# A change to a kernel

A Trainium2 kernel in raw Bass. Each change is traced through the code before it is run; then its result is given, and at the end why.

## The inputs

The reference program's inputs, by name, type and shape:

~~~text
x: float32 [16, 128, 256]
ctx_2048: float32 [16, 128, 256]
L0_attn_wq: float32 [256, 256]
L0_attn_wk: float32 [256, 256]
L0_attn_wv: float32 [256, 256]
L0_attn_wo: float32 [256, 256]
L0_attn_bern_u: float32 [1, 16]
L0_ffn_router_w: float32 [32, 256]
L0_ffn_e_bias: float32 [32]
L0_ffn_W_gate: float32 [32, 256, 128]
L0_ffn_W_up: float32 [32, 256, 128]
L0_ffn_W_down: float32 [32, 128, 256]
L0_ffn_shared_gate: float32 [256, 256]
L0_ffn_shared_up: float32 [256, 256]
L0_ffn_shared_down: float32 [256, 256]
L1_attn_W_key: float32 [64, 256]
L1_attn_W_value: float32 [64, 256]
L1_attn_W_output: float32 [256, 64]
L1_attn_W_shift: float32 [256, 256]
L1_attn_gate: float32 [256]
L1_attn_time_decay: float32 [64]
L1_attn_time_first: float32 [64]
L1_attn_ln_gamma: float32 [256]
L1_attn_ln_beta: float32 [256]
L1_ffn_router_w: float32 [256, 8]
L1_ffn_gate_up_w: float32 [8, 256, 256]
L1_ffn_down_w: float32 [8, 128, 256]
L1_ffn_shared_gate_w: float32 [256, 128]
L1_ffn_shared_up_w: float32 [256, 128]
L1_ffn_shared_down_w: float32 [128, 256]
~~~

## The kernel

This version passes the check below. Parts that the changes do not touch are left out, as marked.

~~~python
from contextlib import ExitStack
import concourse.bass as bass
from concourse import mybir
F32 = mybir.dt.float32
I32 = mybir.dt.int32
U32 = mybir.dt.uint32
ALU = mybir.AluOpType
ACT = mybir.ActivationFunctionType
AX = mybir.AxisListType
NB, T, D = 16, 128, 256
KT = D // 128
EPS = 1e-5
# ... lines 13 to 74 left out
def await_count(eng, sem, count):
    if isinstance(count, int) and count <= 0:
        return
    eng.wait_ge(sem, count)
# ... lines 79 to 87 left out
    def did(self, ins):
        ins.then_inc(self.sem, 1)
        self.n += 1
    def sync(self, eng, but=0):
        await_count(eng, self.sem, self.base + self.n - but)
def buffer_uses(n, past=0):
    return lambda k, m: (n - k + past) // m + 1
def pipeline(eng, step, head, unroll, last_phase, count=None, per_step=0, total=NB,
             past=0, per_turn=None, begun=0, between=None):
# ... lines 97 to 114 left out
        count.base, count.n = base + turns * n0, 0
# ... lines 116 to 119 left out
def decoder_kernel(nc, A, out):
    with ExitStack() as ctx:
# ... lines 122 to 144 left out
        dve_chain, act_chain = Count(sem("dve_done")), Count(sem("act_done"))
# ... lines 146 to 229 left out
        scope.close()
        ctx.callback(scope.close)
        h_all = sb("h_all", [128, NB, D])
        m_hc = sb("m_hc", [128, 2, D])
        RING = 8
        wgu = sb("wgu", [128, EXS, KT, 2 * I0])
        wdn = sb("wdn", [128, EXS, D])
        m_wr = sb("m_wr", [128, KT, EX0])
        m_wgu = sb("m_wgu", [128, KT, 2 * SH0])
        m_wdn = sb("m_wdn", [128, KT, D])
        m_hT = sb("m_hT", [128, 2, KT, T])
        m_sig = sb("m_sig", [128, 2, SH0])
        m_hid = sb("m_hid", [128, 2, SH0])
        m_hidT = sb("m_hidT", [128, KT, T])
        m_bias = sb("m_bias", [128, EX0])
        RG = 4
        l_hT = h_all[:, :, :].rearrange("p (t b) c -> p t (b c)", t=KT).rearrange("p t (b c) -> p t b c", b=NB)
        r_score = sb("r_score", [128, 2, RG, EX0])
        r_own = sb("r_own", [128, RG, EX0])
        r_sc = sb("r_sc", [128, RG, EX0])
        r_hot = sb("r_hot", [128, RG, TOP0, EX0])
        r_t = sb("r_t", [128, RG, TOP0, EX0])
        r_g = [sb(f"r_g{i}", [128, RG, GROUPS]) for i in range(2)]
        r_pair = [sb(f"r_pair{i}", [128, RG, GROUPS, 2]) for i in range(2)]
# ... lines 254 to 260 stand in the diff
        r_chosen = sb("r_chosen", [128, RG, EX0])
        r_seen = sb("r_seen", [128, EX0])
        r_all = sb("r_all", [128, EX0])
        r_w = sb("r_w", [128, RG, TOP0])
        r_sum = sb("r_sum", [128, RG])
        r_k = [sb(f"r_k{i}", [128, RG, TOP0]) for i in range(3)]
        GB = 4
        both = sb("both", [128, NB * ROW + GB * TOP0 * D])
        rows = both[:, 0:NB * ROW].rearrange("p (b d) -> p b d", b=NB)
        g_y = both[:, NB * ROW:].rearrange("p (b k d) -> p b k d", b=GB, k=TOP0)
        m_slot = sb("m_slot", [128, NB, TOP0], U32)
        r_taken, m_logit_in_psum = (sem(x) for x in ("r_taken", "m_logit_in_psum"))
        XBUF = 4
        LOADS0, SENT0 = EX0 // 2 // XBUF, EX0 // 4
        GU = (1, 4)
        d_x = sb("d_x", [128, XBUF, ROW])
        d_xT = sb("d_xT", [128, 2, KT, CAP])
        d_sig = sb("d_sig", [CAP, I0])
        d_hid = sb("d_hid", [CAP, 2, I0])
        d_hidT = sb("d_hidT", [128, 2, CAP])
        YBUF = 8
        e_x = c_e[:, 1].rearrange("p a b c -> p (a b c)")[:, 0:2 * XBUF * ROW].rearrange("p (q a d) -> p q a d", q=XBUF, a=2)
        e_y = c_e[0:CAP, 0].rearrange("p a b c -> p (a b c)")[:, 0:YBUF * D].rearrange("p (a b) -> p a b", a=YBUF)
        d_own = sb("d_own", [CAP, 2, TOP0])
# ... lines 285 to 294 left out
        (m_h_ready, m_hT_in_psum, m_hT_ready, m_gu_in_psum, m_sig_ready, m_hid_ready, m_hidT_in_psum,
         m_hidT_ready, m_out_in_psum, m_s_ready, m_hot_ready, m_rank_in_psum, m_slot_ready, rows_sent) = (
            sem(x) for x in (
                "m_h_ready", "m_hT_in_psum", "m_hT_ready", "m_gu_in_psum", "m_sig_ready", "m_hid_ready",
                "m_hidT_in_psum", "m_hidT_ready", "m_out_in_psum", "m_s_ready", "m_hot_ready",
# ... lines 300 to 376 left out
        def stats(dve, count, b, ready=None, way=0):
# ... lines 378 to 381 left out
        def stats_part(dve, count, b, part, ready=None, way=0):
# ... lines 383 to 385 left out
            elif part == 1:
# ... lines 387 to 391 left out
        def pool_rstd(pool, b, done, stats_of=None, ready=None):
            await_count(pool, stats_of or stats_ready, done + b + 1)
# ... lines 394 to 478 left out
        def attn_scalar(act):
            nc.scalar.preload_act_table_set("natural_log_exp_and_others")
            count = act_chain
            def step(n, u, uses):
                p0, p1 = u % 2, (u - 1) % 2
                if live(n, 4):
                    await_count(act, a_o_in_psum, n - 5)
                    for q in range(4):
                        act.wait_ge(a_pT_in_psum, 4 * (n - 4) + q + 1)
                        nc.scalar.copy(a_pT[:, p0, 4 * q:4 * q + 4, :].rearrange("p h c -> p (h c)"),
                                       bank[0:NK0, 4 + q, :]).then_inc(a_pT_ready, 1)
                if live(n, 2):
                    act.wait_ge(a_qkT_in_psum, n - 1)
                    await_count(act, a_s_in_psum, n - 3)
                    nc.scalar.copy(a_qT[:, p0].rearrange("p t c -> p (t c)"),
                                   bank[:, 3, 0:KT * T]).then_inc(a_qT_ready, 1)
                if live(n, 0):
# ... lines 496 to 498 left out
                    nc.scalar.copy(a_hT[:, p0], src).then_inc(a_hT_ready, 1)
                    nc.scalar.copy(a_hTk[:, p0, :, 0:SINK], src[:, :, 0:SINK]).then_inc(a_hT_ready, 1)
                    nc.scalar.copy(a_hTk[:, p0, :, SINK:NK0], src[:, :, REC0:T]).then_inc(a_hT_ready, 1)
# ... lines 502 to 505 left out
                if live(n, 1):
                    act.wait_ge(a_qkv_in_psum, n)
                    await_count(act, a_vp_ready, 2 * (n - VBUF))
                    nc.scalar.copy(a_v[:, (u - 1) % VBUF, :], bank[0:NK0, 2, 0:D]).then_inc(a_v_ready, 1)
# ... lines 510 to 517 left out
        def attn_vector(dve):
            count = dve_chain
            def step(n, u, uses):
# ... lines 521 to 583 left out
                if live(n, 1):
# ... lines 585 to 589 left out
                    half = HD0 // 2
                    for c, s in ((0, half), (half, 0)):
                        count.did(nc.vector.tensor_tensor(
                            rot[:, :, c:c + half], raw[:, :, s:s + half],
                            rope_sin[:, c:c + half].unsqueeze(1).to_broadcast([128, heads, half]),
# ... lines 595 to 647 left out
        def weigh(pe, b, par, den, pv):
            for half in range(2):
                for j in range(4):
                    w = half_ones[:, par, :] if den else c_vT[:, b % 2, half, 2 * j + par, :]
                    mm = nc.tensor.matmul(
                        bank[32 * j:32 * j + 32, pv, den * D:den * D + D], w,
                        c_e[:, b % 2, par, j, half * D:half * D + D],
                        start=(par == 0 and den == 0 and half == 0), stop=(par == 1 and half == 1),
                        tile_position=(0, 32 * j), skip_group_check=True)
            return mm
        def cross0_tensor(pe, done):
            S = cross
            def scores(t, par):
                pe.wait_ge(S["k_ready"], 2 * t + 1 + par)
                pe.wait_ge(S["qm_ready"], 2 * t + 1 + par)
                for mh in range(2):
                    for j in range(4):
                        if mh == 0:
                            if par == 0 and j < 2:
                                await_count(pe, S["max_ready"], HX * (t - 1) + 7 + j)
                            elif par == 0:
                                await_count(pe, S["e_ready"], HX * (t - 3) + 5 + j - 2)
                            elif j < 2:
# ... lines 671 to 678 left out
                        if mh == 1:
                            mm.then_inc(S["s_in_psum"], 1)
            def scores_T(t, par):
                b = t - 2
                if par == 0:
                    pe.wait_ge(S["q1_ready"], b + 1)
                for half in range(2):
                    for j in range(4):
                        if half == 0:
                            if par == 0 and j < 2:
                                await_count(pe, S["e_ready"], HX * (b - 1) + 7 + j)
                            elif par == 0:
                                await_count(pe, S["max_ready"], min(HX * t + 1 + j - 2, HX * NB))
                            elif j < 2:
                                await_count(pe, S["e_ready"], HX * b + 3 + j)
                            else:
                                await_count(pe, S["max_ready"], min(HX * t + 5 + j - 2, HX * NB))
                        mm = nc.tensor.matmul(
                            bank[:, ring0(t, 4 + 8 * par + j), half * D:half * D + D],
                            head_rows(c_k[:, b % 4, par, half * 128:half * 128 + 128], j),
                            head_rows(c_q1[:, b % 2, par, :], j), start=True, stop=True,
                            tile_position=(32 * j, 0))
                        if half == 1:
                            mm.then_inc(S["sT_in_psum"], 1)
# ... lines 703 to 709 stand in the diff
                            bank[:, 3, par * D + mh * 128:par * D + mh * 128 + 128],
                            c_max[:, t % 2, par, mh, :], ident)
                mm.then_inc(S["mT_in_psum"], 1)
            pe.wait_ge(a_pT_ready, 4 * NB)
            pe.wait_ge(a_qk_ready, NB)
# ... lines 715 to 725 stand in the diff
                    pe.wait_ge(S["vT_ready"], 2 * (t - 2))
                    pe.wait_ge(S["e_ready"], HX * (t - 3) + 4)
                    if t == 3:
# ... lines 729 to 744 stand in the diff
                    pe.wait_ge(S["e_ready"], HX * (t - 3) + 8)
                    weigh(pe, t - 3, 1, 0, 0)
# ... lines 747 to 756 stand in the diff
                if j == 0:
                    await_count(act, cross["pv_done"], c - 1)
                nc.scalar.activation(c_e[:, b % 2, par, j, :], bank[:, banks[j], :], ACT.Exp,
                                     scale=scale).then_inc(cross["e_ready"], 1)
        def inverse_log(act, c, pv):
            act.wait_ge(cross["pv_done"], c + 1)
            await_count(act, cross["att_ready"], c)
            act_chain.did(nc.scalar.activation(c_inv[:, :], bank[:, pv, D:2 * D], ACT.Ln))
        def inverse(act):
            act_chain.sync(act)
# ... lines 767 to 773 stand in the diff
                    act.wait_ge(S["mT_in_psum"], t)
                    await_count(act, S["q1_ready"], t - 1)
                    nc.scalar.copy(c_mx[:, :], bank[:, 3, :]).then_inc(S["mx_ready"], 1)
                if 4 <= t < NB + 4:
                    inverse(act)
                if t == 2:
                    act.wait_ge(slots_zero, 16 * 9)
                if 2 <= t < NB + 2:
# ... lines 782 to 796 stand in the diff
        def attend(dve, b, c, pv, done):
            dve.wait_ge(cross["inv_ready"], c + 1)
            await_count(dve, x_ready, done + b)
            nc.vector.tensor_tensor(c_att[:, :], bank[:, pv, 0:D], c_inv[:, :],
                                    ALU.mult).then_inc(cross["att_ready"], 1)
        def cross0_vector(dve, done):
            S, count = cross, dve_chain
            def row_max(t, par, j):
                dve.wait_ge(S["s_in_psum"], HX * t + 4 * par + j + 1)
                if par == 0 and j == 0:
                    dve.wait_ge(pad_ready, 3)
                    await_count(dve, S["mT_in_psum"], t - 1)
                at = parity_rows(par, j)
                nc.vector.tensor_reduce(
                    c_max[:, t % 2, par, :, at:at + 1],
# ... lines 812 to 818 stand in the diff
                        if t < NB:
                            row_max(t, par, j)
                        if b >= 0 and par == 0 and j == 1:
                            attend(dve, b, b, 0, done)
                        if b >= 0 and par == 1 and j < 3:
                            if j == 0:
                                dve.wait_ge(x_ready, done + b + 1)
                            else:
                                count.sync(dve)
                            stats_part(dve, count, b, j)
# ... lines 829 to 839 stand in the diff
            hold(pool)
            pick = c_vT_in[:, b % 2].rearrange("p a (j o c) -> p a j o c", o=2, c=DX)
            for odd in range(2):
                nc.gpsimd.tensor_copy(
                    c_vT[:, b % 2].rearrange("p a (j o) c -> p a j o c", o=2)[
                        :, :, :, odd, DX * odd:DX * odd + DX],
                    pick[:, :, :, odd, :]).then_inc(cross["vT_ready"], 1)
        def residual(pool, b, c):
            pool.wait_ge(cross["att_ready"], c + 1)
            nc.gpsimd.tensor_tensor(x_sb[:, b, :], c_att[:, :], x_sb[:, b, :], ALU.add).then_inc(x_ready, 1)
        def cross0_prepare(pool, b):
            S, count = cross, pool_chain
            if b == 0:
                pool.wait_ge(const_loaded, 16)
            pool.wait_ge(S["ctx_in"][b % 2], 16 * (b // 2 + 1))
            await_count(pool, S["sT_in_psum"], HX * (b - 3))
            for par in range(2):
                nc.gpsimd.tensor_scalar(
                    c_k[:, b % 4, par, :], c_ctx[:, b % 2, :], table("parity")[:, par:par + 1],
                    table("one_row")[:, par:par + 1], ALU.mult, ALU.add).then_inc(S["k_ready"], 1)
            pool.wait_ge(rstd_ready, NB + b + 1)
            count.did(nc.gpsimd.tensor_tensor(c_rm[:, b % 2, :], rstd[:, b:b + 1].to_broadcast([128, 2]),
                                              table("parity"), ALU.mult))
# ... lines 863 to 866 left out
            await_count(pool, S["s_in_psum"], HX * (b - 1))
            await_count(pool, S["q1_ready"], b - 1)
            for par in range(2):
                nc.gpsimd.tensor_scalar(
                    c_qm[:, b % 2, par, :], x_sb[:, b, :], c_rm[:, b % 2, par:par + 1],
                    c_nm[:, b % 2, par:par + 1], ALU.mult, ALU.add).then_inc(S["qm_ready"], 1)
        def cross0_gpsimd(pool, rdone):
            S = cross
            for t in range(NB + 5):
                if 1 <= t <= NB:
                    pool.wait_ge(S["mx_ready"], t)
                    pool.wait_ge(S["qm_ready"], 2 * t)
                    await_count(pool, S["sT_in_psum"], HX * (t - 2))
                    nc.gpsimd.tensor_tensor(
                        c_q1[:, (t - 1) % 2].rearrange("p o m -> p (o m)"),
                        c_qm[:, (t - 1) % 2].rearrange("p o m -> p (o m)"), c_mx[:, :],
                        ALU.subtract).then_inc(S["q1_ready"], 1)
                if 4 <= t < NB + 4:
                    residual(pool, t - 4, t - 4)
                if 2 <= t + 1 < NB:
                    cross0_prepare(pool, t + 1)
                if 2 <= t < NB + 2:
                    weights_padded(pool, t - 2, t - 2)
# ... lines 890 to 904 stand in the diff
            nc.gpsimd.tensor_scalar(rows[:, b, 0:D], x_sb[:, b, :], moments[:, b, 0:1], rstd[:, b:b + 1],
                                    ALU.subtract, ALU.mult).then_inc(m_h_ready, 1)
        def load_context(sp, b, c, used):
            S = cross
            await_count(sp, *used)
            sp.dma_start(c_ctx[:, b % 2, :], A["context"][b]).then_inc(S["ctx_in"][b % 2], 16)
        def load_contextT(sp, b, c):
            S = cross
            await_count(sp, S["vT_ready"], 2 * (c - 1))
            sp.dma_start(c_vT_in[:, b % 2],
                         A["contextT"][b].rearrange("(a p) t -> p a t", p=128)).then_inc(S["vT_in"][b % 2], 16)
        def cross0_sync(sp):
            for t in range(NB + 1):
                if t < NB:
                    load_context(sp, t, t, (cross["k_ready"], 2 * (t - 1)))
                if t >= 1:
                    load_contextT(sp, t - 1, t - 1)
                if t == 1:
                    sp.wait_ge(x_ready, NB)
                    load_router_inputs(sp)
                if t == 3:
                    zero_slots(sp)
                if t == 4:
# ... lines 928 to 931 left out
        def cross1_tensor(pe, done):
            S = cross
            def scores_T(t, par):
# ... lines 935 to 938 left out
                for half in range(2):
                    for j in range(4):
                        if half == 0:
                            if par == 0 and j == 1:
                                pe.wait_ge(S["ss_ready"], min(t, NB))
                            elif par == 0:
                                if b:
                                    pe.wait_ge(S["e_ready"], HX * (c - 1) + (4 if j == 0 else 3 + j))
                            elif j == 0:
# ... lines 948 to 951 left out
                        mm = nc.tensor.matmul(
                            bank[:, ring1(t, 5 * par + j), half * D:half * D + D],
                            head_rows(c_kn[:, b % 2, half * 128:half * 128 + 128], j),
                            head_rows(c_qn[:, b % 2, par, :], j), start=True, stop=True,
                            tile_position=(32 * j, 0))
                        if half == 1:
# ... lines 958 to 963 left out
            for t in range(NB + 9):
# ... lines 965 to 974 left out
                if 3 <= t < NB + 3:
                    pe.wait_ge(S["vT_ready"], 2 * (NB + t - 2))
                    pe.wait_ge(S["e_ready"], HX * (NB + t - 3) + 4)
                    if t == 3:
                        pe.wait_ge(x_ready, done)
# ... lines 980 to 997 left out
            for g in range(NB // RG):
                shared_down(pe, g, done + NB)
                if g + 2 < NB // RG:
                    shared_gate_up(pe, g + 2)
        def cross1_scalar(act):
            S, count = cross, act_chain
            for t in range(NB + 9):
                if t == NB + 4:
                    nc.scalar.preload_act_table(ACT.Sigmoid)
# ... lines 1007 to 1031 left out
        def cross1_vector(dve, done, rdone):
# ... lines 1033 to 1035 left out
            for t in range(NB + LG + 8):
# ... lines 1037 to 1045 left out
                if b >= 0:
                    attend(dve, b, NB + b, 4, done)
# ... lines 1048 to 1062 left out
                if b >= 0:
                    dve.wait_ge(x_ready, done + b + 1)
# ... lines 1065 to 1091 left out
                    nc.gpsimd.tensor_tensor(c_sq[:, D:2 * D], c_ctx[:, t % 2, :], c_ctx[:, t % 2, :],
                                            ALU.mult).then_inc(S["sqc_ready"], 1)
                    pool.wait_ge(S["h_ready"], t + 1)
                    pool.wait_ge(S["sqc_ready"], t + 1)
                    nc.gpsimd.tensor_tensor(c_sq[:, 0:D], c_h[:, t % 2, :], c_h[:, t % 2, :],
                                            ALU.mult).then_inc(S["sq_ready"], 1)
                if 4 <= t < NB + 4:
                    residual(pool, t - 4, NB + t - 4)
                if 2 <= t < NB + 2:
                    weights_padded(pool, t - 2, NB + t - 2)
                if 5 <= t < NB + 5:
                    pool_rstd(pool, t - 5, rdone + NB)
                if t == LG + 9:
                    pool.wait_ge(back_to_ready, 2)
                    pool.wait_ge(slots_zero, 16 * 14)
                if t >= LG + 9:
                    send_rows(pool, t - LG - 9)
        def cross1_sync(sp):
            for t in range(NB + 1):
                if t < NB:
                    load_context(sp, t, NB + t, (cross["unit_ready"], 3 * (t - 1)))
                if t >= 1:
                    load_contextT(sp, t - 1, NB + t - 1)
        def turn_rows0(pe, t, r):
# ... lines 1116 to 1122 stand in the diff
        def route_logits0(pe, r):
            if r == 0:
                pe.wait_ge(m_w_loaded, 16 * 4)
            pe.wait_ge(m_hT_ready, r + 1)
            for i in range(KT):
                mm = nc.tensor.matmul(bank[:, 3, D:D + EX0], l_hT[:, i, r, :], m_wr[:, i, :],
# ... lines 1129 to 1139 stand in the diff
                                 r_chosen[:, b:b + 1, :].to_broadcast([128, RG - 1 - b, EX0]),
                                 start=False, stop=False)
            nc.tensor.matmul(m_ranks, ones, r_seen[:, :].unsqueeze(1).to_broadcast([128, RG, EX0]),
                             start=False, stop=True).then_inc(m_rank_in_psum, 1)
        def gate_up0(pe, i):
            g, c = i // 2, i % 2
            pe.wait_ge(m_hT_ready, RG * g + RG)
            await_count(pe, m_hid_ready, i - 1)
            for up in range(2):
                for k in range(KT):
                    mm = nc.tensor.matmul(bank[:, 4 + 2 * c + up, :],
                                          m_wgu[:, k, up * SH0 + c * 128:up * SH0 + c * 128 + 128],
                                          l_hT[:, k, RG * g:RG * g + RG, :], start=(k == 0), stop=(k == KT - 1))
            mm.then_inc(m_gu_in_psum, 1)
        def down0(pe, g, done):
            pe.wait_ge(m_hid_ready, 2 * g + 2)
            for q in range(2 * g, 2 * g + 2):
                await_count(pe, x_ready, done + 2 * (q - 1))
                for i in range(2):
                    b = 2 * (q % 2) + i
                    for c in range(2):
                        mm = nc.tensor.matmul(bank[:, 1 + q % 2, i * D:i * D + D], m_hid0[:, g % 2, c, b * T:b * T + T],
                                              m_wdn[:, c, :], start=(c == 0), stop=(c == 1))
                mm.then_inc(m_out_in_psum, 1)
        def keep_hT0(act, r):
            act.wait_ge(m_hT_in_psum, r + 1)
            nc.scalar.copy(l_hT[:, :, r, :], bank[:, 3, 0:D].rearrange("p (t c) -> p t c", t=KT)
                           ).then_inc(m_hT_ready, 1)
        def exp_scores(g):
            return g < NB // RG - 1
        def keep_scores(act, r):
            g = r // RG
            act.wait_ge(m_logit_in_psum, r + 1)
            await_count(act, m_hot_ready, g - 1)
# ... lines 1174 to 1181 stand in the diff
            nc.scalar.activation(m_sig0[:, i % 2, :], bank[:, 4 + 2 * (i % 2), :], ACT.Sigmoid).then_inc(m_sig_ready, 1)
        def hidden0(dve, i):
            count = dve_chain
            g, c = i // 2, i % 2
            dve.wait_ge(m_sig_ready, i + 1)
            await_count(dve, m_out_in_psum, 2 * (g - 1))
            count.did(nc.vector.tensor_tensor(m_sig0[:, c, :], bank[:, 4 + 2 * c, :], m_sig0[:, c, :], ALU.mult))
            count.sync(dve)
            nc.vector.tensor_tensor(m_hid0[:, g % 2, c, :], bank[:, 5 + 2 * c, :], m_sig0[:, c, :],
                                    ALU.mult).then_inc(m_hid_ready, 1)
        def add0(dve, q):
            dve.wait_ge(m_out_in_psum, q + 1)
            nc.vector.tensor_tensor(x_sb[:, 2 * q:2 * q + 2, :].rearrange("p b d -> p (b d)"), bank[:, 1 + q % 2, :],
                                    x_sb[:, 2 * q:2 * q + 2, :].rearrange("p b d -> p (b d)"),
                                    ALU.add).then_inc(x_ready, 2)
        def route0(dve, g, part):
            count = dve_chain
            tt, ts = nc.vector.tensor_tensor, nc.vector.tensor_scalar
            iota = table("iota32")
            high, low = (x[:, :, :, :] for x in r_pair)
            best, second = r_g[0][:, :, :], r_g[1][:, :, :]
            of = r_sc[:, :, :].rearrange("p b (g c) -> p b g c", c=EX0 // GROUPS)
            rank, slot, over = (x[:, :, :] for x in r_k)
            at = bass.ds(RG * g, RG)
            def seq(ins):
                count.did(ins)
                count.sync(dve)
            def top8(src):
                for b in range(RG):
                    count.did(nc.vector.max(r_top[:, b, :], src[:, b, :]))
                count.sync(dve)
                for b in range(RG):
                    if b == 0:
                        hold(dve)
                    count.did(nc.vector.max_index(r_topi[:, b, :], r_top[:, b, :], src[:, b, :]))
                count.sync(dve)
                seq(nc.vector.tensor_copy(r_pick[:, :, :], r_topi[:, :, 0:TOP0]))
            if part == 0:
                dve.wait_ge(m_s_ready, RG * g + RG)
                kept = r_score[:, g % 2]
                if exp_scores(g):
                    seq(ts(r_own[:, :, :], kept, 1.0, None, ALU.add))
                    seq(nc.vector.reciprocal(r_own[:, :, :], r_own[:, :, :]))
# ... lines 1225 to 1234 stand in the diff
                seq(tt(low[:, :, :, 0], low[:, :, :, 0], low[:, :, :, 1], ALU.max))
                seq(tt(second, second, low[:, :, :, 0], ALU.max))
                seq(tt(best, best, second, ALU.add))
            elif part == 1:
                hold(dve)
                top8(best)
            elif part == 2:
                await_count(dve, m_hot_ready, g)
                seq(tt(r_hot[:, :, 0:TOPG, 0:GROUPS],
                       iota[:, 0:GROUPS].unsqueeze(1).unsqueeze(2).to_broadcast([128, RG, TOPG, GROUPS]),
                       r_pick[:, :, 0:TOPG].unsqueeze(3).to_broadcast([128, RG, TOPG, GROUPS]), ALU.is_equal))
                seq(nc.vector.tensor_reduce(best, r_hot[:, :, 0:TOPG, 0:GROUPS].rearrange("p b k g -> p b g k"),
                                            AX.X, ALU.add))
                seq(tt(of, of, best.unsqueeze(3).to_broadcast([128, RG, GROUPS, EX0 // GROUPS]), ALU.mult))
                seq(ts(r_sc[:, :, :], r_sc[:, :, :], 0.0, None, ALU.add))
            elif part == 3:
                hold(dve)
                top8(r_sc)
            elif part == 4:
                seq(tt(r_hot[:, :, :, :], iota.unsqueeze(1).unsqueeze(2).to_broadcast([128, RG, TOP0, EX0]),
                       r_pick[:, :, :].unsqueeze(3).to_broadcast([128, RG, TOP0, EX0]), ALU.is_equal))
                seq(tt(r_t[:, :, 0:2, :], r_hot[:, :, 0:2, :], r_hot[:, :, 2:4, :], ALU.add))
                tt(r_chosen[:, :, :], r_t[:, :, 0, :], r_t[:, :, 1, :], ALU.add).then_inc(m_hot_ready, 1)
            elif part == 5:
                dve.wait_ge(m_hot_ready, g + 1)
                seq(tt(r_t[:, :, :, :], r_hot[:, :, :, :],
                       r_own[:, :, :].unsqueeze(2).to_broadcast([128, RG, TOP0, EX0]), ALU.mult))
                seq(nc.vector.tensor_reduce(r_w[:, :, :], r_t[:, :, :, :], AX.X, ALU.add))
                seq(nc.vector.tensor_reduce(r_sum[:, :], r_w[:, :, :], AX.X, ALU.add))
                seq(ts(r_sum[:, :], r_sum[:, :], 1e-20, None, ALU.add))
                seq(nc.vector.reciprocal(r_sum[:, :], r_sum[:, :]))
                seq(ts(r_sum[:, :], r_sum[:, :], 2.5, None, ALU.mult))
                count.did(tt(rows[:, at, D:D + TOP0], r_w[:, :, :],
                             r_sum[:, :].unsqueeze(2).to_broadcast([128, RG, TOP0]), ALU.mult))
            elif part == 6:
                dve.wait_ge(m_rank_in_psum, g + 1)
                tt(r_t[:, :, :, :], r_hot[:, :, :, :], m_ranks.unsqueeze(2).to_broadcast([128, RG, TOP0, EX0]),
                   ALU.mult).then_inc(r_taken, 1)
                seq(nc.vector.tensor_reduce(r_all[:, :], r_chosen[:, :, :].rearrange("p b e -> p e b"), AX.X, ALU.add))
                seq(tt(r_seen[:, :], r_seen[:, :], r_all[:, :], ALU.add))
            else:
                dve.wait_ge(r_taken, g + 1)
                seq(nc.vector.tensor_reduce(rank, r_t[:, :, :, :], AX.X, ALU.add))
                count.did(ts(over, rank, float(CAP), DROPPED, ALU.is_ge, ALU.mult))
                seq(nc.vector.scalar_tensor_tensor(slot.rearrange("p b k -> p (b k)"),
                                                   r_pick[:, :, :].rearrange("p b k -> p (b k)"), float(CAP),
                                                   rank.rearrange("p b k -> p (b k)"), ALU.mult, ALU.add))
                seq(tt(slot, slot, over, ALU.add))
# ... lines 1283 to 1291 stand in the diff
                pool.wait_ge(back_to_ready, 1)
            pool.wait_ge(m_slot_ready, b // RG + 1)
            pool.wait_ge(m_h_ready, b + 1)
            for k in range(TOP0):
                pool.indirect_dma_start(
                    out=xp_dram, out_offset=bass.IndirectOffsetOnAxis(ap=m_slot[:, b, k:k + 1], axis=0),
                    in_=rows[:, b, :], in_offset=None, bounds_check=SLOTS - 1,
                    oob_is_err=False).then_inc(rows_sent, 16)
        def expert_tensor(pe):
            def step(n, u, uses):
                if live(n, 0, EX0):
                    pe.wait_ge(d_x_in[n // 2 % XBUF], 16 * (n // 2 // XBUF + 1))
                    await_count(pe, d_xT_ready, n)
                    for t in range(KT):
                        mm = nc.tensor.transpose(bank[:, 0, t * CAP:(t + 1) * CAP],
                                                 e_x[0:CAP, n // 2 % XBUF, n % 2, t * 128:(t + 1) * 128],
                                                 ident[0:CAP, 0:CAP])
                    mm.then_inc(d_xT_in_psum, 1)
                if live(n, 1, EX0):
                    pe.wait_ge(d_xT_ready, n)
                    pe.wait_ge(ring_in[(u - 1) % RING], 32 * uses(1, RING))
                    await_count(pe, d_hid_ready, n - 2)
                    for t in range(KT):
# ... lines 1315 to 1331 left out
        def expert_scalar(act):
            def step(n, u, uses):
                if live(n, 0, EX0):
                    act.wait_ge(d_xT_in_psum, n + 1)
                    await_count(act, d_gu_in_psum, n - 1)
                    nc.scalar.copy(d_xT[:, u % 2].rearrange("p t c -> p (t c)"),
                                   bank[:, 0, 0:KT * CAP]).then_inc(d_xT_ready, 1)
                if live(n, 2, EX0):
                    act.wait_ge(d_hidT_in_psum, n - 1)
                    await_count(act, d_y_in_psum, n - 3)
                    nc.scalar.copy(d_hidT[:, u % 2, :], bank[:, 2, 0:CAP]).then_inc(d_hidT_ready, 1)
                if live(n, 1, EX0):
                    act.wait_ge(d_gu_in_psum, n)
                    await_count(act, d_hid_ready, n - 1)
                    nc.scalar.activation(d_sig[:, :], bank[0:CAP, GU[(u - 1) % 2], 0:I0],
                                         ACT.Sigmoid).then_inc(d_sig_ready, 1)
# ... lines 1348 to 1420 left out
        def shift_tensor(pe, done):
            def step(n, u, uses):
                p1 = (u - 1) % 2
                if live(n, 5):
                    pe.wait_ge(f_state_ready, n - 4)
                    await_count(pe, x_ready, done + n - 5)
# ... lines 1427 to 1461 left out
            pe.wait_ge(x_ready, done)
# ... lines 1463 to 1472 left out
        def shift_scalar(act, done):
            count = act_chain
            def step(n, u, uses):
# ... lines 1476 to 1488 left out
                if live(n, 3):
                    act.wait_ge(f_zT_in_psum, n - 2)
                    await_count(act, f_kv_in_psum, n - 3)
                    nc.scalar.copy(f_zT[:, :, :].rearrange("p t c -> p (t c)"),
                                   bank[:, 2, 0:D]).then_inc(f_zT_ready, 1)
                if live(n, 1):
# ... lines 1495 to 1497 left out
                    half = T // 2
                    nc.scalar.copy(f_hT[:, p1, :, half:T + half], src).then_inc(f_hT_ready, 1)
                    nc.scalar.copy(f_hT[:, p1, :, 0:half], src[:, :, half:T]).then_inc(f_hT_ready, 1)
            nc.scalar.preload_act_table_set("natural_log_exp_and_others")
            act.wait_ge(x_ready, done)
# ... lines 1503 to 1514 left out
        def shift_vector(dve, done, rdone):
            count = dve_chain
            def step(n, u, uses):
# ... lines 1518 to 1555 left out
                if live(n, 5) and not live(n, 0):
                    dve.wait_ge(x_ready, done + n - 4)
                    stats(dve, count, n - 5)
                if live(n, 5) and live(n, 0):
                    dve.wait_ge(x_ready, done + n - 4)
# ... lines 1561 to 1580 left out
            tt, ts = nc.vector.tensor_tensor, nc.vector.tensor_scalar
            dve.wait_ge(f_gate_exp, 1)
            seq(ts(f_gate[:, 1, :], f_gate[:, 0, :], -1.0, 1.0, ALU.mult, ALU.add))
            for t in range(KT):
                count.did(tt(f_wshift[:, t, :], f_wshift[:, t, :], f_gate[:, 0, :], ALU.mult))
                count.did(tt(f_keep[:, t, :], ident, f_gate[:, 1, t * 128:(t + 1) * 128], ALU.mult))
# ... lines 1587 to 1594 left out
        def shift_gpsimd(pool, done, rdone):
# ... lines 1596 to 1631 left out
            nc.tensor.matmul(l_ranks, table("before"), l_chosen[:, :, :], start=True, stop=False)
# ... lines 1633 to 1641 left out
        def shared_gate_up(pe, g):
            pe.wait_ge(l_hT_ready, RG * g + RG)
            await_count(pe, l_hid_ready, g - 1)
            for half in range(2):
                for t in range(KT):
                    mm = nc.tensor.matmul(bank[:, 6 * (g % 2) + half, :], wgu[:, EX1, t, half * I1:half * I1 + I1],
                                          l_hT[:, t, RG * g:RG * g + RG, :], start=(t == 0), stop=(t == KT - 1))
            mm.then_inc(l_gu_in_psum, 1)
        def shared_down(pe, g, done):
            pe.wait_ge(l_hid_ready, g + 1)
            for q in range(2 * g, 2 * g + 2):
                await_count(pe, x_ready, done + 2 * (q - 1))
# ... lines 1654 to 1658 left out
        def keep_hT(act, r):
            act.wait_ge(l_hT_in_psum, r + 1)
            nc.scalar.copy(l_hT[:, :, r, :], bank[:, 3, 0:D].rearrange("p (t c) -> p t c", t=KT)
                           ).then_inc(l_hT_ready, 1)
        def keep_logits(act, r):
            act.wait_ge(l_logit_in_psum, r + 1)
            await_count(act, l_hot_ready, r // LG - 1)
            nc.scalar.copy(l_logit[:, r // LG % 2, r % LG, :], bank[:, 3, D:D + EX1]).then_inc(l_logit_ready, 1)
# ... lines 1667 to 1670 left out
        def pick_probs(act, g):
# ... lines 1672 to 1676 left out
            else:
                nc.scalar.activation(l_prob[:, :, :], r_top[:, 0:LG, 0:TOP1], ACT.Sigmoid).then_inc(l_prob_ready, 1)
        def shared_sigmoid(act, g):
            act.wait_ge(l_gu_in_psum, g + 1)
            await_count(act, l_hid_ready, g)
            nc.scalar.activation(l_sig[:, :], bank[:, 6 * (g % 2), :], ACT.Sigmoid).then_inc(l_sig_ready, 1)
# ... lines 1683 to 1687 left out
        def top_picks(dve, g):
# ... lines 1689 to 1691 left out
            logit = l_logit[:, g % 2]
            for b in range(LG):
                ins = nc.vector.max(r_top[:, b, :], logit[:, b, :])
# ... lines 1695 to 1699 left out
            for b in range(LG):
                if b == 0:
                    hold(dve)
                count.did(nc.vector.max_index(r_topi[:, b, :], r_top[:, b, :], logit[:, b, :]))
# ... lines 1704 to 1767 left out
        def plan_vector(dve):
            count = dve_chain
            tt, stt = nc.vector.tensor_tensor, nc.vector.scalar_tensor_tensor
# ... lines 1771 to 1774 left out
            seq(tt(l_over[:, :, :], l_totals.unsqueeze(2).to_broadcast([128, EX1, NB]),
# ... lines 1776 to 1779 left out
            seq(tt(l_past[:, :, :], table("tile").unsqueeze(2).to_broadcast([128, TILES1, EX1]),
# ... lines 1781 to 1783 left out
            seq(tt(l_past[:, :, :], l_past[:, :, :],
# ... lines 1785 to 1825 left out
        def tile_scalar(act):
            for n in range(TILES1 + 3):
                c = EX0 + n
                if n < TILES1:
                    act.wait_ge(d_xT_in_psum, c + 1)
                    act.wait_ge(d_gu_in_psum, c - 1)
                    nc.scalar.copy(t_xT[:, c % 2].rearrange("p t c -> p (t c)"),
                                   bank[:, XT[c % 2], 0:D]).then_inc(d_xT_ready, 1)
                if live(n, 1, TILES1):
                    act.wait_ge(d_gu_in_psum, c)
                    act.wait_ge(d_hid_ready, c - 2)
                    nc.scalar.activation(t_sig[:, (c - 1) % 2, :], bank[:, 6 + (c - 1) % 2, 0:I1],
                                         ACT.Sigmoid).then_inc(d_sig_ready, 1)
                if live(n, 2, TILES1):
                    act.wait_ge(d_hidT_in_psum, c - 1)
                    act.wait_ge(d_y_in_psum, c - 3)
                    nc.scalar.copy(t_hidT[:, c % 2, :], bank[:, HIDT[c % 2], 0:T]
# ... lines 1843 to 1868 left out
        def combine_vector(dve, done):
            dve.wait_ge(x_ready, done)
# ... lines 1871 to 2077 left out
~~~

## The check

Each version is built for the chip and then run in the instruction-level simulator with its race detector on. The run must end, and the outputs must be finite and agree with the reference within bounds. A version can fail by a data race, a semaphore race, a deadlock, NaN or inf, wrong values, a read of memory that it has not written, or a refusal by the build. The simulator fills memory that was never written with NaN and refuses most reads of bytes that still belong to an earlier tile. The race detector takes semaphore waits and drains, with what follows from them, as order. Queue order serves between TensorE's matmuls and transposes, except in the row-tile case below; on another engine it does not order a compute instruction's write after an earlier compute instruction's read, whatever the distance. It also counts as data races, when nothing orders them, two engines on one PSUM bank and 32-partition quadrant, reads included; two matmuls from different row tiles of one tiling mode into one bank and quadrant; and two Pool instructions in which different Q7 cores both read or both write the same 16 partitions, the cores being counted from each operand's start partition. A wait on an engine's compute instruction covers its earlier compute instructions. Most reads of SBUF or PSUM bytes last written under another tensor's name are refused, padding included.

## Change 1, to the kernel above

~~~diff
--- before.py
+++ after.py
@@ -254,7 +254,7 @@
         m_ranks = bank[:, 3, D + EX0:D + EX0 + RG * EX0].rearrange("p (b e) -> p b e", e=EX0)
         m_sig0 = c_e[:, 0].rearrange("p a b c -> p (a b c)")[:, 0:1024].rearrange("p (a c) -> p a c", a=2)
         m_hid0 = c_e[:, 0].rearrange("p a b c -> p (a b c)")[:, 1024:3072].rearrange("p (g a c) -> p g a c", g=2, a=2)
-        HIDDEN0 = ({NB + 4: 0, NB + 5: 2, NB + 6: 3, NB + 7: 4, NB + 8: 5, NB + 9: 6, NB + 10: 7}, {NB + 4: 1})
+        HIDDEN0 = ({NB + 4: 0, NB + 5: 2, NB + 6: 3, NB + 7: 4, NB + 8: 5, NB + 9: 6}, {NB + 4: 1})
         r_top = sb("r_top", [128, RG, 8])
         r_topi = sb("r_topi", [128, RG, 8], U32)
         r_pick = sb("r_pick", [128, RG, TOP0])
@@ -703,7 +703,7 @@
             def maxima(t):
                 pe.wait_ge(S["max_ready"], HX * t + HX)
                 await_count(pe, S["mx_ready"], t)
-                await_count(pe, m_s_ready, t - 6)
+                await_count(pe, m_s_ready, t - 5)
                 for par in range(2):
                     for mh in range(2):
                         mm = nc.tensor.transpose(
@@ -715,11 +715,11 @@
             pe.wait_ge(a_v_ready, NB)
             pe.wait_ge(a_oT_ready, NB)
             pe.wait_ge(pad_ready, 3)
-            for t in range(NB + 11):
+            for t in range(NB + 10):
                 if t < NB:
                     scores(t, 0)
                 if ranked_at(t):
-                    rank_rows0(pe, t, (t - RG - 10) // RG)
+                    rank_rows0(pe, t, (t - RG - 9) // RG)
                 if 2 <= t < NB + 2:
                     scores_T(t, 0)
                 if 3 <= t < NB + 3:
@@ -729,16 +729,16 @@
                         pe.wait_ge(x_ready, done)
                     await_count(pe, S["att_ready"], t - 3)
                     weigh(pe, t - 3, 0, 0, 0)
-                if 7 <= t < NB + 7:
-                    turn_rows0(pe, t, t - 7)
+                if 6 <= t < NB + 6:
+                    turn_rows0(pe, t, t - 6)
                 if t < NB:
                     scores(t, 1)
                 if 3 <= t < NB + 3:
                     weigh(pe, t - 3, 0, 1, 0)
                 if t == NB + 3:
                     gate_up0(pe, 0)
-                if 7 <= t < NB + 7:
-                    route_logits0(pe, t - 7)
+                if 6 <= t < NB + 6:
+                    route_logits0(pe, t - 6)
                 if 2 <= t < NB + 2:
                     scores_T(t, 1)
                 if 3 <= t < NB + 3:
@@ -747,10 +747,11 @@
                     weigh(pe, t - 3, 1, 1, 0).then_inc(S["pv_done"], 1)
                 if t < NB:
                     maxima(t)
-                if t in (NB + 5, NB + 7, NB + 9, NB + 10):
-                    down0(pe, (t - NB - 4) // 2, done + NB)
+                if t in (NB + 5, NB + 7, NB + 9):
+                    down0(pe, (t - NB - 5) // 2, done + NB)
                 if NB + 3 <= t < NB + 10:
                     gate_up0(pe, t - NB - 2)
+            down0(pe, 3, done + NB)
         def exps(act, b, c, banks, par, scale):
             for j in range(4):
                 act.wait_ge(cross["sT_in_psum"], HX * c + 4 * par + j + 1)
@@ -767,7 +768,7 @@
             nc.scalar.activation(c_inv[:, :], c_inv[:, :], ACT.Exp, scale=-1.0).then_inc(cross["inv_ready"], 1)
         def cross0_scalar(act):
             S = cross
-            for t in range(NB + 11):
+            for t in range(NB + 10):
                 if 4 <= t < NB + 4:
                     inverse_log(act, t - 4, 0)
                 if 1 <= t <= NB:
@@ -782,15 +783,14 @@
                     exps(act, t - 2, t - 2, [ring0(t, 4 + j) for j in range(4)], 0, DX ** -0.5)
                 if t == NB + 3:
                     nc.scalar.preload_act_table(ACT.Sigmoid)
-                if t == NB + 6:
-                    sigmoid0(act, 3)
-                if 7 <= t < NB + 7:
-                    keep_hT0(act, t - 7)
+                    first_of_last(act)
+                if 6 <= t < NB + 6:
+                    keep_hT0(act, t - 6)
                 if t in (NB + 3, NB + 4):
                     sigmoid0(act, t - NB - 3)
-                if 7 <= t < NB + 7:
-                    keep_scores(act, t - 7)
-                if t == NB + 5 or t >= NB + 7:
+                if 6 <= t < NB + 6:
+                    keep_scores(act, t - 6)
+                if t >= NB + 5:
                     sigmoid0(act, t - NB - 3)
                 if 2 <= t < NB + 2:
                     exps(act, t - 2, t - 2, [ring0(t, 12 + j) for j in range(4)], 1, DX ** -0.5)
@@ -812,7 +812,7 @@
                     bank[:, ring0(t, 8 * par + j), :].rearrange("p (a m) -> p a m", a=2),
                     AX.X, ALU.max).then_inc(S["max_ready"], 1)
             count.did(nc.vector.memset(r_seen[:, :], 0.0))
-            for t in range(NB + 11):
+            for t in range(NB + 10):
                 b = t - 4 if t < NB + 4 else -1
                 for par in range(2):
                     for j in range(4):
@@ -829,11 +829,12 @@
                     route0_at(dve, t, par)
                     if t in HIDDEN0[par]:
                         hidden0(dve, HIDDEN0[par][t])
-                if t in (NB + 6, NB + 8, NB + 10):
+                if t in (NB + 6, NB + 8):
                     add0(dve, t - NB - 6)
                     add0(dve, t - NB - 5)
-            add0(dve, 6)
-            add0(dve, 7)
+            hidden0(dve, 7)
+            for q in range(4, 8):
+                add0(dve, q)
         def weights_padded(pool, b, c):
             pool.wait_ge(cross["vT_in"][b % 2], 16 * (c // 2 + 1))
             await_count(pool, cross["pv_done"], c - 1)
@@ -890,15 +891,15 @@
                 if 5 <= t:
                     pool_rstd(pool, t - 5, rdone + NB)
                     scaled_row(pool, t - 5, rdone + NB)
-                if 15 <= t < 15 + RG:
-                    send_slots(pool, t - 15)
+                if RG + 10 <= t < RG + 10 + RG + 1:
+                    send_slots(pool, t - RG - 10)
                 if t == 1:
                     pool.wait_ge(x_ready, NB)
                     nc.gpsimd.memset(g_y[:, :, :, :], 0.0).then_inc(y_zero, 1)
                     nc.gpsimd.tensor_copy(rows[:, :, D + TOP0:D + 2 * TOP0],
                                           table("back_to").rearrange("p (b k) -> p b k", k=TOP0)
                                           ).then_inc(back_to_ready, 1)
-            for b in range(RG, NB):
+            for b in range(RG + 1, NB):
                 send_slots(pool, b)
         def scaled_row(pool, b, done):
             pool.wait_ge(rstd_ready, done + b + 1)
@@ -1116,7 +1117,7 @@
             pe.wait_ge(m_h_ready, r + 1)
             pe.wait_ge(cross["mx_ready"], min(t, NB))
             await_count(pe, m_s_ready, r)
-            await_count(pe, r_taken, (t - RG - 6) // RG)
+            await_count(pe, r_taken, (t - RG - 5) // RG)
             for i in range(KT):
                 mm = nc.tensor.transpose(bank[:, 3, i * T:(i + 1) * T], rows[:, r, i * 128:(i + 1) * 128], ident)
             mm.then_inc(m_hT_in_psum, 1)
@@ -1129,11 +1130,11 @@
                                       start=(i == 0), stop=(i == KT - 1))
             mm.then_inc(m_logit_in_psum, 1)
         def ranked_at(t):
-            return t >= RG + 10 and t % RG == 2 and t <= NB + 10
+            return t >= RG + 9 and t % RG == 1 and t <= NB + 9
         def rank_rows0(pe, t, g):
             pe.wait_ge(m_hot_ready, g + 1)
             pe.wait_ge(cross["mx_ready"], min(t, NB))
-            pe.wait_ge(m_s_ready, min(t - 7, NB))
+            pe.wait_ge(m_s_ready, min(t - 6, NB))
             nc.tensor.matmul(m_ranks, table("before"), r_chosen[:, :, :], start=True, stop=False)
             for b in range(RG - 1):
                 nc.tensor.matmul(m_ranks[:, b + 1:RG, :], ones,
@@ -1174,8 +1175,15 @@
             kept, logit = r_score[:, g % 2, r % RG, :], bank[:, 3, D:D + EX0]
             if exp_scores(g):
                 nc.scalar.activation(kept, logit, ACT.Exp, scale=-1.0).then_inc(m_s_ready, 1)
+            elif r % RG == 0:
+                nc.scalar.copy(kept, logit).then_inc(m_s_ready, 1)
             else:
                 nc.scalar.activation(kept, logit, ACT.Sigmoid).then_inc(m_s_ready, 1)
+        def first_of_last(act):
+            kept = r_score[:, (NB // RG - 1) % 2, 0, :]
+            act.wait_ge(m_s_ready, NB - RG + 1)
+            act_chain.did(nc.scalar.activation(kept, kept, ACT.Sigmoid))
+            act_chain.sync(act)
         def sigmoid0(act, i):
             act.wait_ge(m_gu_in_psum, i + 1)
             await_count(act, m_hid_ready, i - 1)
@@ -1225,10 +1233,9 @@
                 else:
                     seq(nc.vector.tensor_copy(r_own[:, :, :], kept))
                 seq(tt(r_sc[:, :, :], r_own[:, :, :], m_bias[:, :].unsqueeze(1).to_broadcast([128, RG, EX0]), ALU.add))
-                pairs = r_sc[:, :, :].rearrange("p b (g h c) -> p b g h c", h=2, c=2)
-                for h in range(2):
-                    count.did(tt(high[:, :, :, h], pairs[:, :, :, h, 0], pairs[:, :, :, h, 1], ALU.max))
-                    count.did(tt(low[:, :, :, h], pairs[:, :, :, h, 0], pairs[:, :, :, h, 1], ALU.min))
+                pairs = r_sc[:, :, :].rearrange("p b (g c) -> p b g c", c=2)
+                for out, op in ((high, ALU.max), (low, ALU.min)):
+                    count.did(tt(out.rearrange("p b g h -> p b (g h)"), pairs[:, :, :, 0], pairs[:, :, :, 1], op))
                 count.sync(dve)
                 count.did(tt(best, high[:, :, :, 0], high[:, :, :, 1], ALU.max))
                 count.did(tt(second, high[:, :, :, 0], high[:, :, :, 1], ALU.min))
@@ -1283,9 +1290,9 @@
                 seq(ts(rows[:, at, D + 2 * TOP0:ROW], slot, 1.0, None, ALU.add))
                 ts(m_slot[:, at, :], slot, float(SLOTS), None, ALU.min).then_inc(m_slot_ready, 1)
         def route0_at(dve, t, half):
-            g = (t - RG - 7) // RG
-            if t >= RG + 7 and g < NB // RG:
-                route0(dve, g, 2 * ((t - RG - 7) % RG) + half)
+            g = (t - RG - 6) // RG
+            if t >= RG + 6 and g < NB // RG:
+                route0(dve, g, 2 * ((t - RG - 6) % RG) + half)
         def send_slots(pool, b):
             if b == 0:
                 pool.wait_ge(slots_zero, 16 * 14)
~~~

### Trace

1. The hunks, in order.
 - HIDDEN0 loses its entry `NB + 10: 7`.
 - `maxima` waits for `m_s_ready` at `t - 5`. It writes PSUM bank 3.
 - PE loop: `range(NB + 10)`; rows turned and routed at `t - 6`; rank at `(t-RG-9)//RG`; `down0(pe, 3, ...)` moved behind the loop.
 - ACT loop: `range(NB + 10)`; `first_of_last` added; `keep_hT0`/`keep_scores` at `t - 6`; sigmoid0 calls regrouped.
 - DVE loop: `range(NB + 10)`; `hidden0(dve, 7)` and `add0` 4 to 7 behind it.
 - Pool: `send_slots` for 0 to 4 in the loop from t = 14, the rest from RG + 1.
 - `turn_rows0`, `ranked_at`, `rank_rows0`, `route0_at` each shift by one step.
 - `keep_scores` copies raw logits for the first row of the last group; `first_of_last` applies Sigmoid in place on `r_score`.
 - `pairs` and the high/low operations are reshaped.

2. Bank 3, middle trip t = 13 (NB = 16, RG = 4). PE runs `rank_rows0` with g = (13-13)//4 = 0. It waits for `m_hot_ready` 1, `mx_ready` 13 and `m_s_ready` min(7,16) = 7. Row 6's scores were kept at t = 12, which makes the count 7. So ACT's copy into `c_mx` and its previous score read precede the ranks. `route0_at` gives g = (13-10)//4 = 0 with parts 6 and 7 at t = 13, and part 4 at t = 12. The DVE read of `m_ranks` (part 6) waits for `m_rank_in_psum` 1. Then `turn_rows0(13, 7)` waits for `r_taken` (13-9)//4 = 1, so PE writes bank 3 again only after that read. The bank is ordered.

3. Does `maxima(13)` overwrite bank 3 too early? It waits for `m_s_ready` 13-5 = 8, which is row 7, kept in this same step. The DVE read of the ranks is already covered by step 2's `r_taken`. First trip: t = 6 turns row 0, and maxima waits for 1. Last: t = 15 handles row 9 and waits for 10. Last row turned: t = 21, row 15. Ranks at t = 13, 17, 21 and 25, with g = 0 to 3; t = 25 is inside range 26. No bank conflict appears.

4. Can the earlier turn wait for ever? Row t-6 needs `m_h_ready` t-5. Pool writes row t-6 in its step t-1. That step's `cross0_prepare(t)` needs `s_in_psum` HX*(t-1), which PE gave in step t-1. No cycle there. The weight load behind `m_w_loaded` is in left-out lines, and they are unchanged.

5. `first_of_last`. Row 12 is kept at t = 18: `r % RG == 0` and g = 3, so it is a plain copy that raises `m_s_ready` to 13. At t = 19 ACT waits for 13, writes Sigmoid in place and syncs on `act_chain`. DVE part 0 for g = 3 runs at t = 22 after `m_s_ready` 16, whose increments come from later ACT instructions; a wait covers an engine's earlier ones. `kept` was written by row 12's copy, so nothing unwritten is read. That closes.

6. `pairs`: "p b (g c)" with c = 2 gives the same adjacent pairs, and `(g h)` merges the contiguous last two dims of `r_pair`. Max and min land at the old positions. Values are unchanged.

7. Pool sends: t = 14 to 18 give b = 0 to 4, then 5 to 15, so each row is sent once. b = 4 at t = 18 needs `m_slot_ready` 2, which is g = 1 part 7 on DVE at t = 17. DVE step 17 needs only Pool's step 17 and earlier. No cycle.

8. The shared expert's chain has eight units. PE: `gate_up0(0)` at t = 19, then `gate_up0(t - 18)` for t = 19 to 25, hence 1 to 7. All eight are issued. `gate_up0(7)` at t = 25 waits for `m_hid_ready` 6, met by `hidden0(5)` at t = 24.

9. DVE: `hidden0` 0 and 1 at t = 20, 2 at 21, 3 at 22, 4 at 23, 5 at 24, 6 at 25, then 7 behind the loop. All eight are issued. `hidden0(7)` opens with `dve.wait_ge(m_sig_ready, i + 1)`, that is, 8.

10. Does ACT issue eight sigmoids? In the new loop, `if t in (NB + 3, NB + 4): sigmoid0(act, t - NB - 3)` gives 0 at t = 19 and 1 at t = 20. `if t >= NB + 5: sigmoid0(act, t - NB - 3)` gives 2 at 21, 3 at 22, 4 at 23, 5 at 24 and 6 at 25. With `range(NB + 10)` the last t is 25, so index 7 would need t = 26. The old loop, `range(NB + 11)`, reached t = 26 and issued `sigmoid0(act, 7)` there; its separate call at `NB + 6` supplied 3, so the old total was eight. The new total is seven.

11. Is there a tail call as on PE and DVE? The ACT hunk covers the loop to its end, the `exps(..., 1, ...)` line, and the next printed line is `def attend`. PE gained `down0(pe, 3, ...)` after its loop and DVE gained `hidden0(dve, 7)`, but ACT gained nothing. `first_of_last` increments `act_chain`, not `m_sig_ready`. The unprinted callers are unchanged, and they did not need to add an eighth sigmoid before, since the old loop already made eight.

12. Consequence. `m_sig_ready` stops at 7 and DVE halts in `hidden0(7)`, waiting for 8. PE's `down0(3)` waits for `m_hid_ready` 2*3+2 = 8, and `hidden0(7)` is the one that would raise it. DVE never reaches `add0` 4 to 7, so `x_ready` falls short and the next phase's waits on it stay closed. Nothing on ACT's remaining queue is seen to raise `m_sig_ready`.

13. Weighing. The bank 3 shift, the in-place Sigmoid, the pairing and the sends all close on printed waits. The missing `sigmoid0(act, 7)` leaves a wait short by one on every schedule, and no race was found that comes before it. The forecast is a hang late in this layer, with DVE stuck on `m_sig_ready` and PE on `m_hid_ready`.

Verdict before the run: it deadlocks (chance of passing: 3 in 100).

### Result

The version deadlocked.

~~~text
DeadlockException: Deadlock detected!
simulate(): machine quiescent with 8 timeline(s) still parked — deadlock:
  The program has branches, so an instruction said to be still to come may never run.
  Core 0: DVE is stuck at I-10693 (EventSemaphore, just before kernel.py:1196): m_sig_ready (Sem184) is 7 and must be >= 8. Everything found on this core that adds to it has run; ACT I-7542 (Activation, kernel.py:1190) is the last in program order.
  Core 0: ACT is stuck at I-7544 (TensorCopy, kernel.py:1344): d_xT_in_psum (Sem198) is 0 and must be >= 1. PE I-2977 (Matmult, kernel.py:1313) would add 1, but comes 11 instructions after I-2964, where PE is stuck; 70 more instructions would add to it.
  Core 0: PE is stuck at I-2964 (EventSemaphore, just before kernel.py:1162): m_hid_ready (Sem185) is 7 and must be >= 8. DVE I-10696 (TensorTensor, kernel.py:1198) would add 1, but comes 2 instructions after I-10693, where DVE is stuck.
  Core 0: PL is stuck at I-13629 (EventSemaphore, just before kernel.py:1402): d_to_ready (Sem177) is 0 and must be >= 1. DVE I-10716 (TensorScalarPtr, kernel.py:1391) would add 1, but comes 16 instructions after I-10693, where DVE is stuck; 54 more instructions would add to it.
  Core 0: SP is stuck at I-14749 (DMACopy, kernel.py:1422): d_y_ready (Sem206) is 0 and must be >= 1. DVE I-10728 (TensorScalarPtr, kernel.py:1375) would add 1, but comes 23 instructions after I-10693, where DVE is stuck; 70 more instructions would add to it.
~~~

## Trying a fix

Steps 10 to 12 found this: `m_sig_ready` stands at 7 against `hidden0(7)`'s 8 at kernel.py:1196, and `m_hid_ready` at 7 against the 8 of `down0(3)` at 1162. ACT needs `sigmoid0(act, 7)` behind its shortened loop, matching the tails on PE and DVE.

~~~diff
--- before.py
+++ after.py
@@ -795,4 +795,5 @@
                 if 2 <= t < NB + 2:
                     exps(act, t - 2, t - 2, [ring0(t, 12 + j) for j in range(4)], 1, DX ** -0.5)
+            sigmoid0(act, NB // 2 - 1)
         def attend(dve, b, c, pv, done):
             dve.wait_ge(cross["inv_ready"], c + 1)
~~~

The eighth sigmoid waits for `m_gu_in_psum` 8, from `gate_up0(7)` at t = 25, and `m_hid_ready` 6, from `hidden0(5)` at t = 24; neither needs ACT's later work. `hidden0(7)`, `down0(3)` and `add0` 4 to 7 then follow. The remaining risk is a second fault in the expert phase, such as a race on banks 1 and 2 after the last adds; the old kernel also ran its last two adds behind the loop, so this weighs little. Chance of passing: 87 in 100.

The patched version passed the check.

The run confirms that the eighth sigmoid ends the hang and that no second fault shows behind it in the simulator; the patched version was not run on a chip. The patch cures the fault: the missing activation is computed, not merely counted. It gives up no part of the change. A call guarded to run at the end of ACT's trip t = 25 would give ACT the same instructions in the same order, since `exps` does not run in that trip.

## Why change 1 failed

The rule comes from the code: a wait for a count that no remaining instruction supplies never ends. Before the change, ACT's last trip issued the eighth sigmoid and so met the count that `hidden0` asks for. A chip's engines wait on semaphores likewise, so a run there would hang too (not run).

The trace in hindsight. The forecast was right, by the real cause. Step 10 decided it by counting the sigmoid calls against the loop's range; steps 9, 11 and 12 supplied the consumer, the missing tail call and the spread.

Step 4 is false in one detail: PE's step t raises `s_in_psum` to HX*(t+1), so the count HX*(t-1) is reached in PE's step t-2, not t-1. Its conclusion, no cycle, stands, since the count comes earlier than stated.

Steps 4 and 11 touched left-out lines (the weight load, later callers); the message settles the latter, since everything that adds to `m_sig_ready` had run. The patched version's pass supports the closures on bank 3, the in-place Sigmoid and the sends, in the simulator only.

To carry over. When a software-pipelined loop is shortened by a trip, count for each engine every call the dropped trip made, and check that the calls that remain still raise each semaphore to the highest count that a wait asks for.
